# A change to a kernel

A Trainium2 kernel in raw Bass. Each change is traced through the code before it is run; then its result is given, and at the end why.

## The inputs

From the reference program:

~~~python
kernel_name = 'mk_gnn_resnorm_d4_gnn_r8_f6b61e'
~~~

The reference program's inputs, by name, type and shape:

~~~text
x: float32 [12500, 128]
src: int32 [200000]
dst: int32 [200000]
edge_type_200: int32 [200000]
L0_gnn_W: float32 [128, 128]
L1_gnn_W1r: float32 [128, 128]
L1_gnn_W1i: float32 [128, 128]
L1_gnn_b1r: float32 [128]
L1_gnn_b1i: float32 [128]
L1_gnn_t1r: float32 []
L1_gnn_t1i: float32 []
L1_gnn_eb1r: float32 [128]
L1_gnn_eb1i: float32 [128]
L1_gnn_W2r: float32 [128, 128]
L1_gnn_W2i: float32 [128, 128]
L1_gnn_b2r: float32 [128]
L1_gnn_b2i: float32 [128]
L1_gnn_t2r: float32 []
L1_gnn_t2i: float32 []
L1_gnn_eb2r: float32 [128]
L1_gnn_eb2i: float32 [128]
L2_gnn_emb_rel: float32 [200, 128]
L2_gnn_loop_weight: float32 [128, 128]
L2_gnn_attn_fc_w: float32 [128, 384]
L2_gnn_attn_fc2_w: float32 [1, 128]
L3_gnn_W1: float32 [128, 128]
L3_gnn_b1: float32 [128]
L3_gnn_W2: float32 [128, 128]
L3_gnn_b2: float32 [128]
~~~

## The kernel

This version passes the check below. Parts that the changes do not touch are left out, as marked.

~~~python
import itertools
from contextlib import ExitStack
import numpy as np
import concourse.bass as bass
from concourse import mybir
F32 = mybir.dt.float32
BF16 = mybir.dt.bfloat16
I32 = mybir.dt.int32
U32 = mybir.dt.uint32
ALU = mybir.AluOpType
ACT = mybir.ActivationFunctionType
AX = mybir.AxisListType
P = 128
NODES, EDGES, D = 12500, 200000, 128
# ... lines 15 to 18 left out
EDGE_ROWS = -(-EDGES // P)
STEPS = EDGE_ROWS + NODE_TILES - 1
STEP_GROUPS = -(-STEPS // P)
STEP_COLS = STEP_GROUPS * P
QUARTER = STEP_COLS // 4
FAR = 1 << 20
DEG = 2 * EDGES // NODES
LANE = DEG * P
LANE_BITS = LANE.bit_length() - 1
# ... lines 28 to 32 left out
LOAD_COLS = EDGES // LOAD_PARTS
PIECES = 3
AW = 132
A_DEN, A_NMAX, A_SDST = D, D + 1, D + 2
GATHER_WORDS = 2048
GATHER_SLOTS = 14
ATTENTION_SLOTS = 2 * GATHER_SLOTS
STEP_SLOTS = 8
TILE_SLOTS = 8
# ... lines 42 to 44 left out
MASK = 2.0 ** 100
# ... lines 46 to 52 left out
TURN_BANKS = LANE // (4 * P)
# ... lines 54 to 59 left out
GROUPS = LANE // P
GROUP_COLS = 4 * NODE_TILES
HOT_GROUPS = 4
DENSE = 58
GATHERED = NODE_TILES - DENSE
SECOND = 21
DENSE2 = NODE_TILES - SECOND
BUILT = DENSE2 - DENSE
ROUND = DENSE * GROUPS
DENSE_LEAD = GROUPS + 2
HOT_AHEAD = DENSE_LEAD + HOT_GROUPS + 1
ACCS, LANES, SECOND_LANES = 4, 4, 3
LAPS = DEG // ACCS
FIRST_SLOT, SECOND_SLOT = NODE_TILES * SPLIT_COLS + GROUPS * GROUP_COLS, NODE_TILES * SPLIT_COLS
# ... lines 74 to 79 stand in the diff
    def up(self):
        self.n += 1
        return 1
class Rings:
    def __init__(self, sems, passes):
        self.sems, self.slots, self.base, self.sizes = sems, {}, {}, {}
        used = [0] * len(sems)
        for name, slots, sizes in passes:
            self.slots[name], self.base[name], self.sizes[name] = slots, list(used), sizes
            for i, size in enumerate(sizes):
                used[i % slots] += size
    def slot(self, name, i):
        return i % self.slots[name]
    def landed(self, name, i):
        s = self.slot(name, i)
        return self.sems[s], 16 * (self.base[name][s] + sum(self.sizes[name][s:i + 1:self.slots[name]]))
def weave(main, side, main_total, side_total, after=0):
# ... lines 97 to 116 left out
def due(now, hop, total, stride):
    item, early = divmod(now - hop, stride)
    return item if not early and 0 <= item < total else None
def sort_table():
    table, buffer, done, turns, turned = [], 0, 0, 0, False
    def stage(distance, run):
        nonlocal buffer, done, turned
        table.append(("stage", distance, run, buffer, done, turns, turned))
        buffer, done, turned = 1 - buffer, done + (2 if run >= LANE else 4), False
    def turn():
        nonlocal buffer, turns, turned
        table.extend(("turn", b, 0, buffer, done, turns, turned) for b in range(TURN_BANKS))
        buffer, turns, turned = 1 - buffer, turns + 1, True
    def rescale(bit):
        nonlocal done, turned
        table.append(("rescale", bit, 0, buffer, done, turns, turned))
        done, turned = done + 1, False
    for k in range(1, SORT_BITS + 1):
        if k > LANE_BITS:
            turn()
            for j in range(k - 1, LANE_BITS - 1, -1):
                stage(1 << (j - LANE_BITS), (1 << (k - LANE_BITS)) if k < SORT_BITS else LANE)
# ... lines 139 to 142 left out
        for j in range(min(k, LANE_BITS) - 1, -1, -1):
            stage(1 << j, (1 << k) if k < LANE_BITS else LANE)
        if signed:
            rescale(k - LANE_BITS)
    return table, buffer, done, turns
# ... lines 148 to 182 left out
def program(nc, stack, a, out):
    def sb(name, shape, dt=F32):
        return stack.enter_context(nc.sbuf_tensor(name, shape, dt))
    def sem(name):
        return stack.enter_context(nc.semaphore(name))
    arena = sb("arena", [P, ACC_WORDS + NODE_TILES * D])
    acc, x_all = arena[:, 0:ACC_WORDS], arena[:, ACC_WORDS:]
    keys_all = sb("keys", [P, 2 * LANE])
    keys = [keys_all[:, 0:LANE], keys_all[:, LANE:]]
    window_idx = sb("window_idx", [P, DEG * NODE_TILES], U32)
    step_data = sb("step_data", [P, 3 * STEP_COLS])
    src_idx, dst_local = step_data[:, 0:STEP_COLS].bitcast(U32), step_data[:, STEP_COLS:2 * STEP_COLS]
    tile_row = step_data[0:1, 2 * STEP_COLS:].bitcast(I32)
    edge_type = sb("edge_type", [P, STEP_COLS], BF16)
    gather_ring = sb("gather_ring", [P, GATHER_WORDS])
    onehot = sb("onehot", [P, STEP_SLOTS, P])
    ident = sb("ident", [P, P])
    iota_row = sb("iota_row", [P, P])
    ones = sb("ones", [P, P])
    ident_half = sb("ident_half", [P, P], BF16)
    iota_half = sb("iota_half", [P, P], BF16)
# ... lines 204 to 209 left out
    small = sb("small", [P, TILE_SLOTS, 16])
    step_small = sb("step_small", [P, STEP_SLOTS, 8])
# ... lines 212 to 233 left out
    bank_all = [stack.enter_context(nc.psum_tensor(f"bank{i}", [P, 512], F32)) for i in range(8)]
    pass_bank, tile_bank = bank_all[0:4], bank_all[4:8]
# ... lines 236 to 246 left out
    step_rows = scratch_table("step_rows", (P, 3 * STEP_COLS), F32)
# ... lines 248 to 256 left out
    counts = [a_[:, at:at + COUNT_WORDS].bitcast(BF16).rearrange("p (w h) -> p w h", h=NODE_TILES)
              for a_, at in ((arena, 0), (keys_all, 2 * LANE - COUNT_WORDS))]
# ... lines 259 to 262 left out
    high_iota_int = arena[:, LANE:LANE + GROUP_COLS].bitcast(I32)
    quad_int = arena[:, LANE + GROUP_COLS:LANE + GROUP_COLS + 1].bitcast(I32)
    quad_base = small[:, TILE_SLOTS - 1, 0:1]
    digits = small[:, 4:6, :].rearrange("p s c -> p (s c)").bitcast(I32)
# ... lines 267 to 274 left out
    high_hot = [[a_[:, i * HOT_GROUPS * GROUP_COLS // 2:(i + 1) * HOT_GROUPS * GROUP_COLS // 2].bitcast(
        BF16).rearrange("p (g e) -> p g e", e=GROUP_COLS) for i in range(2)] for a_ in (keys_all, gather_ring)]
# ... lines 277 to 283 left out
    pieces_many = keys[1][:, 0:TILE_SLOTS * SPLIT_COLS].bitcast(BF16).rearrange(
        "p (s r k c) -> p s r k c", s=TILE_SLOTS, r=2, k=PIECES)
    rest_many = keys[1][:, TILE_SLOTS * SPLIT_COLS:].rearrange("p (s c) -> p s c", c=2 * D)
    score_all = inv_deg
    edge_score = keys[0][:, 0:STEPS]
    picked = window_idx[:, DEG * GATHERED:DEG * GATHERED + STEPS].bitcast(F32)
    edge_coef, edge_norm = edge_score, window_idx[:, 0:STEPS].bitcast(F32)
# ... lines 291 to 293 left out
    consts_made = sem("pool_constants_made")
    prep_vector = Tally(sem("vector_prep_steps"))
    prep_products = sem("tensor_prep_products")
    prep_copies = sem("scalar_prep_copies")
    evolved = sem("scalar_evolution_steps")
    bounds_landed = sem("boundary_rows_landed")
    edges_landed = [sem(f"edge_rows_landed{i}") for i in range(2)]
    x_loaded = sem("x_loaded")
# ... lines 302 to 308 stand in the diff
    step_added = sem("step_added")
    sort_stepped = sem("sort_steps")
    sort_turned = sem("sort_transposes")
    sort_copied = sem("sort_turns_copied")
    deg_stepped = sem("degree_steps")
    deg_rooted = sem("degree_rooted")
    tile_a = sem("tile_first_product")
    tile_a_copied = sem("tile_first_copied")
# ... lines 317 to 367 left out
    norms_made = sem("source_norms_made")
    mean_rows_set = sem("mean_rows_set")
    coefs_made = sem("coefficients_made")
    a_coefs = sem("attention_coefficients_kept")
    conv_lines = sem("convolution_line_made")
    conv_messages = sem("convolution_message_made")
    score_steps = sem("score_split_steps")
    a_hot = sem("attention_edges_hot")
# ... lines 376 to 382 stand in the diff
    a_max = sem("attention_running_max")
    a_alpha = sem("attention_rescale")
    a_kept = sem("attention_max_kept")
    a_weight = sem("attention_weight_made")
    a_weight_turned = sem("attention_weight_turned")
    a_weight_copied = sem("attention_weight_copied")
    a_summed = sem("attention_step_summed")
    a_added = sem("attention_step_added")
# ... lines 391 to 397 left out
    s_int = scratch[:, 0:STEP_COLS].bitcast(I32)
    j_row = scratch[:, STEP_COLS:2 * STEP_COLS]
    passed = scratch[:, 2 * STEP_COLS:3 * STEP_COLS]
    spare = 3 * STEP_COLS
# ... lines 402 to 414 left out
    times = small[:, TILE_SLOTS - 2, 0:4]
# ... lines 416 to 418 left out
    offs_next, first, last, n_steps, some = take(1), take(1), take(1), take(1), take(1)
# ... lines 420 to 424 left out
    ev = small[:, TILE_SLOTS - 1, 0:16]
    pair_src = keys[1][0:LOAD_PARTS, 0:LOAD_COLS].bitcast(I32)
    pair_dst = keys[1][0:LOAD_PARTS, LOAD_COLS:2 * LOAD_COLS].bitcast(I32)
# ... lines 428 to 437 left out
    high_store, low_store = (keys[0][0:LOAD_PARTS, at:at + HIST_SLOTS * HIST_COLS * w // 2].bitcast(BF16).rearrange(
        "p (s c w) -> p s c w", s=HIST_SLOTS, c=HIST_COLS) for at, w in ((0, NODE_TILES), (2 * LANE // 4, P)))
# ... lines 440 to 459 left out
    def hist_vector(e):
        for i in range(HIST_GROUPS):
# ... lines 462 to 464 left out
            for of, to, width, made in ((high_half, high_store, NODE_TILES, hist_high),
                                        (low_half, low_store, P, hist_low))[0:1 if far(i) else 2]:
                e.tensor_tensor(to[:, s, :, :],
                                of[:, cols].rearrange("p (c o) -> p c o", o=1).to_broadcast(
                                    [LOAD_PARTS, HIST_COLS, width]),
                                iota_half[0:LOAD_PARTS, 0:width].rearrange("p (o w) -> p o w", o=1).to_broadcast(
                                    [LOAD_PARTS, HIST_COLS, width]), ALU.is_equal).then_inc(made)
# ... lines 472 to 477 left out
    def hist_scalar(e):
        for i in range(HIST_GROUPS):
            if far(i):
# ... lines 481 to 483 left out
                for c in range(HIST_COLS):
                    at = i * HIST_COLS + c
                    e.activation(to[:, c, :], iota_half[0:LOAD_PARTS, :], ACT.Abs, bias=low_digit[:, at:at + 1],
                                 scale=-1.0).then_inc(hist_far)
                e.wait_ge(hist_far, HIST_COLS * FARS[i + 1])
                e.activation(to, to, ACT.Relu, bias=ones[0:LOAD_PARTS, 0:1], scale=-1.0).then_inc(hist_near)
# ... lines 490 to 529 left out
    def prep_pool_program(e):
# ... lines 531 to 542 left out
        e.iota(s_int, pattern=[[1, STEP_COLS]], base=0, channel_multiplier=0).then_inc(consts_made)
# ... lines 544 to 555 left out
    def prep_vector_program(e):
# ... lines 557 to 562 left out
        own().tensor_copy(iota_half[:, :], row_int).then_inc(n.sem, n.up())
        own().tensor_copy(ident_half[:, :], ident[:, :]).then_inc(n.sem, n.up())
# ... lines 565 to 573 left out
        own().tensor_reduce(whole, below, AX.X, ALU.add).then_inc(n.sem, n.up())
# ... lines 575 to 577 left out
        for part, halves_ in ((7, (high_half,)), (P - 1, (low_half, low_digit))):
            own().tensor_scalar(hist_int, pair_src, part, None,
                                ALU.logical_shift_right if part == 7 else ALU.bitwise_and).then_inc(n.sem, n.up())
# ... lines 581 to 585 left out
        own().tensor_reduce(in_row, row_below, AX.X, ALU.add).then_inc(n.sem, n.up())
# ... lines 587 to 592 left out
        own().tensor_copy(first, as_int).then_inc(n.sem, n.up())
# ... lines 594 to 597 left out
        own().tensor_tensor(n_steps, last, first, ALU.subtract).then_inc(n.sem, n.up())
# ... lines 599 to 602 left out
        own().tensor_tensor(row_base, first, step_end, ALU.subtract).then_inc(n.sem, n.up())
# ... lines 604 to 641 left out
        own().memset(keys[0][:, :], KEY_PAD).then_inc(n.sem, n.up())
        for half, (node, nbr) in enumerate(((pair_src, pair_dst), (pair_dst, pair_src))):
            part = key_bits[:, half * LOAD_COLS:(half + 1) * LOAD_COLS]
            own().tensor_scalar(part, node, NODE_BITS, KEY_BIAS, ALU.logical_shift_left,
                                ALU.bitwise_or).then_inc(n.sem, n.up())
            own().tensor_tensor(part, part, nbr, ALU.bitwise_or).then_inc(n.sem, n.up())
# ... lines 648 to 653 left out
    def prep_tensor_program(e):
# ... lines 655 to 671 left out
        for g in range(STEP_GROUPS):
# ... lines 673 to 675 left out
            for k in range(3):
                e.transpose(tile_bank[2 + s][:, k * P:(k + 1) * P], edge_rows_f[s][:, k * P:(k + 1) * P],
                            ident[:, :]).then_inc(made)
# ... lines 679 to 684 left out
        for source, rows, n in ((raw_w["L0_gnn_W"], P, 1), (raw_w["L1_gnn_W1r"], P, 1), (raw_w["L1_gnn_W1i"], P, 1),
# ... lines 686 to 689 left out
            e.transpose(tile_bank[1][:, 0:rows], source, ident[0:rows, 0:rows]).then_inc(made)
# ... lines 691 to 698 left out
    def prep_scalar_program(e):
# ... lines 700 to 702 left out
        for rows, targets in ((P, ((w0T[:, :], 1.0),)), (P, ((w1T[:, 0:D], 1.0),)), (P, ((w1T[:, D:], 1.0),)),
# ... lines 704 to 708 left out
            for to, scale in targets:
                e.activation(to, tile_bank[1][:, 0:rows], ACT.Copy, scale=scale).then_inc(prep_copies)
        e.wait_ge(prep_products, PE_EDGES_END + N_TURNS + 3)
        e.activation(loop_w[:, D:D + 2], tile_bank[1][:, 256:258], ACT.Copy).then_inc(prep_copies)
        e.activation(small[:, 0, 0:1], tile_bank[1][:, 258:259], ACT.Copy).then_inc(prep_copies)
        e.wait_ge(prep_copies, N_TURN_COPIES + 2)
        e.activation(rel_cols, ones[:, :], ACT.Copy, scale=small[:, 0, 0:1]).then_inc(prep_copies)
        e.wait_ge(prep_products, PE_REL)
        e.activation(rel_score[:, :], tile_bank[1][:, 260:260 + RELATIONS], ACT.Copy).then_inc(prep_copies)
# ... lines 718 to 726 left out
        A, B, Q, C, S, SA, CA, TMP, U, POS, NEG, K = range(12)
# ... lines 728 to 788 left out
    def evo_scalar(e):
        B, Q, SA, CA, TMP, K = (ev[:, i:i + 1] for i in (1, 2, 5, 6, 7, 11))
        for layer in range(2):
# ... lines 792 to 796 left out
            e.activation(Q, B, ACT.Exp, scale=-2.0).then_inc(evolved)
# ... lines 798 to 816 left out
    SUM_COLS, SUMS = D + 4, D + 2
    HOT_LEAD, ADD_LAG = 5, 2
    N_SUM_BANKS = len(pass_bank)
    def attention_row(j):
        s = j % ATTENTION_SLOTS
        room = gather_ring if s < GATHER_SLOTS else keys_all[:, STEP_COLS:]
        at = (s % GATHER_SLOTS) * ROW_COLS
        return room[:, at:at + T3W]
# ... lines 825 to 835 left out
    def sum_scalar(e, lap_):
        for i in range(-HOT_LEAD, STEPS + ADD_LAG):
            j = i + HOT_LEAD
            if j < STEPS:
                h = onehot[:, j % STEP_SLOTS, :]
                if j >= STEP_SLOTS:
                    e.wait_ge(step_summed, lap_ * STEPS + j - STEP_SLOTS + 1)
                e.activation(h, iota_row[:, :], ACT.Abs, bias=dst_local[:, j:j + 1], scale=-1.0).then_inc(hot_made)
                e.wait_ge(hot_made, 2 * (lap_ * STEPS + j) + 1)
                e.activation(h, h, ACT.Relu, bias=ones[:, 0:1], scale=-1.0).then_inc(hot_made)
            yield
    def sum_tensor(e, name, lap_):
        e.wait_ge(ring_ones, (lap_ + 1) * GATHER_SLOTS)
        for i in range(-HOT_LEAD, STEPS + ADD_LAG):
            if 0 <= i < STEPS:
                e.wait_ge(hot_made, 2 * (lap_ * STEPS + i + 1))
                e.wait_ge(*rings.landed(name, i))
                if i >= N_SUM_BANKS:
                    e.wait_ge(step_added, lap_ * STEPS + i - N_SUM_BANKS + 1)
                e.matmul(pass_bank[i % N_SUM_BANKS][:, 0:SUMS], onehot[:, i % STEP_SLOTS, :],
                         ring_at(rings.slot(name, i), SUM_COLS, SUMS), start=True, stop=True).then_inc(step_summed)
            yield
    class Registers:
# ... lines 859 to 862 left out
        def parts(self, e, j, *columns):
            if j % self.N == 0:
                n = min(self.N, STEP_COLS - j)
                e.load(self.regs[0:n], tile_row[0:1, j:j + n])
            scale, rows = (2, acc[:, :].bitcast(BF16)) if self.halves else (1, acc)
            value = e.snap(self.regs[j % self.N], min_val=0, max_val=NODE_TILES * AW)
            if self.halves:
                value = e.snap(value * scale, min_val=0, max_val=scale * NODE_TILES * AW)
            return [rows[:, lo:scale * NODE_TILES * AW + hi][:, bass.ds(value, hi - lo)] for lo, hi in columns]
    def sum_vector(e, name, lap_, regs):
        for s in range(rings.slots[name]):
            e.memset(ring_at(s, SUM_COLS, SUMS)[:, SUMS - 1:SUMS], 1.0).then_inc(ring_ones)
        for i in range(-HOT_LEAD, STEPS + ADD_LAG):
            j = i - ADD_LAG
            if j >= 0:
                part, = regs.parts(e, j, (0, SUMS))
# ... lines 879 to 881 left out
                e.tensor_tensor(part, part, pass_bank[j % N_SUM_BANKS][:, 0:SUMS], ALU.add).then_inc(step_added)
# ... lines 883 to 886 left out
        for what, arg, run, buffer, done, turns, turned in SORT:
# ... lines 888 to 894 left out
                    e.wait_ge(prep_vector.sem, mark["keys"])
# ... lines 896 to 936 left out
        for what, b, _, buffer, done, turns, _ in SORT:
# ... lines 938 to 965 left out
        for what, b, _, buffer, done, turns, _ in SORT:
# ... lines 967 to 996 left out
        before = sum(d * len(range(t % slots, NODE_TILES, n)) if t % slots < n else 0 for n, d in stages)
# ... lines 998 to 1021 left out
        for now in ends0():
# ... lines 1023 to 1046 left out
    def finish0_scalar(e):
        e.wait_ge(deg_stepped, 2)
        e.activation(norm_dst[:, :], norm_dst[:, :], ACT.Sqrt).then_inc(deg_rooted)
        for now in ends0():
# ... lines 1051 to 1072 left out
            if (t := due(now, 3, NODE_TILES, 2)) is not None:
                e.wait_ge(tile_b, t + 1)
                e.activation(narrow_many[:, t % 8, :], bank_all[t % 8][:, P:2 * P], ACT.Relu,
                             scale=inv_deg[:, t:t + 1]).then_inc(tile_b_out)
# ... lines 1077 to 1083 left out
        for now in ends0():
# ... lines 1085 to 1099 left out
    def finish0_sync(e):
        for t in range(NODE_TILES + 2):
# ... lines 1102 to 1105 left out
            if t >= 2:
                i = t - 2
                e.wait_ge(piece_made[4], i + 1)
                for r in range(2):
                    e.dma_start(split_rows[r][:, i * SPLIT_COLS:(i + 1) * SPLIT_COLS].rearrange(
                        "p (k c) -> p k c", k=PIECES), pieces_many[:, i % 8, r, :, :]).then_inc(piece_stored[i % 8], 16)
# ... lines 1112 to 1124 left out
    def hot_vector(e, b):
# ... lines 1126 to 1129 left out
        if g == 0:
            entries, first = (entries_late, DENSE) if late else (entries_first, 0)
# ... lines 1132 to 1143 left out
        if i == 0:
            if c >= 2:
                e.wait_ge(built, HOT_GROUPS * (c - 1))
            e.tensor_tensor(
# ... lines 1148 to 1150 left out
                ALU.is_equal).then_inc(lows_made)
        e.tensor_scalar(highs[:, i, :], high_iota, high_code[t % 2][:, g:g + 1], None, ALU.is_equal).then_inc(highs_made)
# ... lines 1153 to 1160 left out
    def count_scalar(e, b):
        t, g = divmod(b, GROUPS)
        e.wait_ge(built, b + 1)
        e.activation(counts[t % 2][:, 4 * g:4 * g + 4, :],
                     count_bank[b % 4][:, 0:GROUP_COLS].rearrange("p (q h) -> p q h", q=4), ACT.Copy).then_inc(counted)
# ... lines 1166 to 1188 left out
    def first_gpsimd(e):
        e.wait_ge(steps_saved, 32)
        for lane, j, r, _ in lane_rounds(GATHERED, LANES):
            if r:
                e.wait_ge(*lane_landed("first", LANES, j, r - 1))
# ... lines 1194 to 1204 left out
        for now in range(-DENSE_LEAD, FIRST_END):
# ... lines 1206 to 1233 left out
    def first_vector(e):
# ... lines 1235 to 1237 left out
        for now in range(-HOT_AHEAD, FIRST_END):
# ... lines 1239 to 1252 left out
            if (due_ := ending(now, 0)) is not None:
# ... lines 1254 to 1267 left out
                else:
                    j = t - DENSE
                    e.wait_ge(*lane_landed("first", LANES, j, LAPS - 1))
# ... lines 1271 to 1325 left out
    def first_scalar(e):
# ... lines 1327 to 1331 left out
        for now in range(-DENSE_LEAD, FIRST_END):
# ... lines 1333 to 1358 left out
            if (due_ := ending(now, 9)) is not None:
                q, t = due_
                e.wait_ge(tile_a, lap(1, q))
                e.activation(turned_few[:, q % 4, :], end_bank[q % 2][:, 0:2 * D], ACT.Copy).then_inc(tile_a_copied)
# ... lines 1363 to 1366 left out
            if (due_ := ending(now, 25)) is not None:
# ... lines 1368 to 1371 left out
                e.activation(piece_few[:, q % 4, 0:D], narrow_few[:, q % 4, :], ACT.Copy).then_inc(piece_made[0])
            if (due_ := ending(now, 31)) is not None:
                q, t = due_
                e.wait_ge(piece_made[1], lap(1, q))
                e.activation(piece_few[:, q % 4, D:2 * D], wide_few[:, q % 4, re], ACT.Copy).then_inc(piece_made[2])
            if (due_ := ending(now, 37)) is not None:
                q, t = due_
                e.wait_ge(piece_made[3], lap(1, q))
                e.activation(piece_few[:, q % 4, 2 * D:], wide_few[:, q % 4, re], ACT.Copy).then_inc(piece_made[4])
            yield
    def first_tensor(e):
        e.wait_ge(tile_end, NODE_TILES)
        for now in range(-DENSE_LEAD, FIRST_END):
# ... lines 1385 to 1404 left out
            if (due_ := ending(now, 7)) is not None:
# ... lines 1406 to 1411 left out
                e.transpose(bank[:, im], o[:, im], ident[:, :]).then_inc(tile_a)
# ... lines 1413 to 1419 left out
    def rel_vector(e):
# ... lines 1421 to 1426 left out
        own().memset(edge_score, 0.0).then_inc(n.sem, n.up())
        for r in range(RELATIONS):
            own().tensor_scalar(picked, edge_type[:, 0:STEPS], float(r), rel_score[:, r:r + 1], ALU.is_equal,
                                ALU.mult).then_inc(n.sem, n.up())
            own().tensor_tensor(edge_score, edge_score, picked, ALU.add).then_inc(n.sem, n.up())
# ... lines 1432 to 1453 left out
    def window2_vector(e):
        for now in range(SECOND_END):
# ... lines 1456 to 1461 left out
            if (due_ := ending2(now, 0)) is not None:
# ... lines 1463 to 1478 left out
                else:
                    j = t - DENSE2
                    rows = next_lanes[:, j % SECOND_LANES, :]
                    e.wait_ge(*lane_landed("second", SECOND_LANES, j, LAPS - 1))
                    e.tensor_tensor(rows[:, 0:2 * D], rows[:, 0:2 * D], rows[:, 2 * D:], ALU.add).then_inc(dense_added)
                    e.wait_ge(dense_added, ADDS * q + 1)
                    e.tensor_tensor(v, rows[:, 0:D], own, ALU.add).then_inc(dense_added)
                    e.wait_ge(dense_added, ADDS * q + 2)
                    e.tensor_tensor(v, rows[:, D:2 * D], v, ALU.add).then_inc(dense_added)
            if (due_ := ending2(now, 2)) is not None:
                q, t = due_
                e.wait_ge(dense_added, ADDS * q + 3)
                e.bn_stats(small[:, q % 4, 0:6], narrow_few[:, q % 4, :]).then_inc(ln_stats)
# ... lines 1492 to 1498 left out
            if (due_ := ending2(now, 13)) is not None:
                q, t = due_
                s = q % 4
                product, row = end_part(q, D + 2), wide_few[:, s, :]
# ... lines 1503 to 1505 left out
                e.memset(row[:, D:D + 1], 1.0).then_inc(tile_c)
                e.tensor_copy(row[:, D + 1:D + 2], product[:, D:D + 1]).then_inc(tile_c_copied)
                e.tensor_copy(row[:, D + 2:T3W], edge_values[:, t, :]).then_inc(tile_d)
                e.tensor_tensor(turned_few[:, s, P:], row[:, 0:D], product[:, 0:D], ALU.add).then_inc(mix_steps)
                e.tensor_copy(score_all[:, t:t + 1], product[:, D + 1:D + 2]).then_inc(tile_d_out)
            yield
    def window2_scalar(e):
# ... lines 1513 to 1517 left out
        for now in range(SECOND_END):
# ... lines 1519 to 1531 left out
            if (due_ := ending2(now, 9)) is not None:
                q = due_[0]
                e.wait_ge(tile_a, lap(2, q))
                e.activation(turned_few[:, q % 4, 0:P], end_part(q, P), ACT.Copy).then_inc(tile_a_copied)
    def window2_tensor(e):
        e.wait_ge(sums_made, NODE_TILES)
        e.wait_ge(tile_c_copied, lap(1, NODE_TILES - 1))
        for now in range(SECOND_END):
# ... lines 1540 to 1551 left out
            if (due_ := ending2(now, 8)) is not None:
# ... lines 1553 to 1557 left out
                e.transpose(end_part(q, P), wide_few[:, q % 4, 0:D], ident[:, :]).then_inc(tile_a)
# ... lines 1559 to 1563 left out
    def window2_sync(e):
        e.wait_ge(tile_end, lap(1, NODE_TILES - 1))
        e.dma_start(step_data[:, 0:2 * STEP_COLS], step_rows[:, 0:2 * STEP_COLS]).then_inc(steps_back, 16)
# ... lines 1567 to 1587 left out
        e.dma_start(step_data[0:1, 2 * STEP_COLS:], step_rows[0:1, 2 * STEP_COLS:]).then_inc(steps_back, 16)
# ... lines 1589 to 1593 left out
    def sums_vector(e):
        rows = acc.rearrange("p (t c) -> p t c", c=AW)[:, 0:NODE_TILES, :]
        parts = acc.bitcast(BF16).rearrange("p (t c) -> p t c", c=2 * AW)[:, 0:NODE_TILES,
                                                                          2 * A_SDST:2 * A_SDST + PIECES]
# ... lines 1598 to 1601 left out
        e.memset(rows[:, :, A_NMAX:A_NMAX + 1], NO_MAX).then_inc(score_steps)
        e.tensor_copy(parts[:, :, 0], score_all[:, :]).then_inc(score_steps)
        e.wait_ge(score_steps, 3)
        e.tensor_tensor(score_all[:, :], score_all[:, :], parts[:, :, 0], ALU.subtract).then_inc(score_steps)
        e.wait_ge(score_steps, 4)
        e.tensor_copy(parts[:, :, 1], score_all[:, :]).then_inc(score_steps)
        e.wait_ge(score_steps, 5)
        e.tensor_tensor(score_all[:, :], score_all[:, :], parts[:, :, 1], ALU.subtract).then_inc(score_steps)
        e.wait_ge(score_steps, 6)
# ... lines 1611 to 1742 stand in the diff
                e.activation(step_small[:, s, 3:4], nmax, ACT.Exp, bias=step_small[:, s, 2:3],
                             scale=-1.0).then_inc(a_alpha)
                e.wait_ge(a_alpha, j + 1)
                e.activation(nmax, step_small[:, s, 2:3], ACT.Identity).then_inc(a_kept)
# ... lines 1747 to 1753 stand in the diff
    first_column = keys[1][:, 3 * TILE_SLOTS * D:3 * TILE_SLOTS * D + P]
    def ends3(hops):
        return range(NODE_TILES + hops)
    HOPS3 = 8
    VALUES = 5
    def finish3_vector(e):
        rows_acc = acc[:, 0:NODE_TILES * AW].rearrange("p (t c) -> p t c", c=AW)
        dens = rows_acc[:, :, A_DEN]
        e.wait_ge(a_added, STEPS)
# ... lines 1763 to 1772 left out
        for now in ends3(HOPS3):
# ... lines 1774 to 1779 left out
            if (t := due(now, 2, NODE_TILES, 1)) is not None:
                s = t % 8
                v, row = result_many[:, s, :], own_many[:, s, :]
                e.wait_ge(own3[s], 16 * (t // 8 + 1))
                e.wait_ge(tile_d, lap(3, t))
                e.scalar_tensor_tensor(v, row, alone[:, t:t + 1], v, ALU.mult, ALU.add).then_inc(ln_in)
                e.wait_ge(ln_in, lap(2, t))
                e.bn_stats(small[:, s, 0:6], v).then_inc(ln_stats)
# ... lines 1788 to 1805 left out
    def finish3_tensor(e):
        e.wait_ge(ln_out, lap(2, 0))
        e.wait_ge(a_added, STEPS)
        e.transpose(bank_all[0][:, 0:P], x_tile(0), ident[:, :]).then_inc(first_turned)
        e.wait_ge(first_made, 2)
        e.matmul(bank_all[0][:, P:2 * P], first_column, l3w1[:, :], start=True, stop=True).then_inc(first_turned)
    def finish3_scalar(e):
        for now in ends3(HOPS3):
            if now == 7:
                e.wait_ge(first_turned, 1)
                e.activation(small[:, 0, 13:14], bank_all[0][:, 0:1], ACT.Copy).then_inc(first_made)
                e.wait_ge(first_made, 1)
                e.activation(first_column, ones[:, :], ACT.Copy, scale=small[:, 0, 13:14]).then_inc(first_made)
                e.wait_ge(first_turned, 2)
                e.activation(first_row[:, :], bank_all[0][:, P:2 * P], ACT.Copy).then_inc(first_made)
            if (t := due(now, 4, NODE_TILES, 1)) is not None:
                norm_std(e, 2, t, t % 8)
    CONV_SLOTS, CONV_LAG = 8, 4
    lines, messages = (gather_ring[:, i * CONV_SLOTS * D:(i + 1) * CONV_SLOTS * D].rearrange(
        "p (s c) -> p s c", s=CONV_SLOTS) for i in range(2))
    def conv_gpsimd(e):
        for j in range(STEPS):
            if j >= CONV_SLOTS:
                e.wait_ge(step_summed, STEPS + j - CONV_SLOTS + 1)
            e.tensor_scalar(onehot[:, j % CONV_SLOTS, :], iota_row[:, :], dst_local[:, j:j + 1], None,
# ... lines 1831 to 1837 stand in the diff
                if j >= CONV_SLOTS:
                    e.wait_ge(conv_messages, j - CONV_SLOTS + 1)
                e.scalar_tensor_tensor(lines[:, j % CONV_SLOTS, :], first_row[:, :], edge_coef[:, j:j + 1], l3b1[:, :],
                                       ALU.mult, ALU.add).then_inc(conv_lines)
            if now >= CONV_LAG:
                j = now - CONV_LAG
                part, = regs.parts(e, j, (0, D))
                if j == 0:
# ... lines 1846 to 1849 left out
                e.tensor_tensor(part, part, bank_all[j % CONV_SLOTS][:, 0:D], ALU.add).then_inc(step_added)
    def conv_scalar(e):
        for j in range(STEPS):
# ... lines 1853 to 1855 left out
            e.activation(messages[:, j % CONV_SLOTS, :], lines[:, j % CONV_SLOTS, :], ACT.Relu,
                         scale=edge_norm[:, j:j + 1]).then_inc(conv_messages)
    def conv_tensor(e):
        e.wait_ge(first_made, 3)
        for j in range(STEPS):
# ... lines 1861 to 1864 left out
            e.matmul(bank_all[j % CONV_SLOTS][:, 0:D], onehot[:, j % CONV_SLOTS, :], messages[:, j % CONV_SLOTS, :],
                     start=True, stop=True).then_inc(step_summed)
    HOPS4 = 10
    def finish4_vector(e):
        e.wait_ge(step_added, 2 * STEPS)
        for now in ends3(HOPS4):
# ... lines 1871 to 1876 left out
            if (t := due(now, 4, NODE_TILES, 1)) is not None:
# ... lines 1878 to 1882 left out
                e.bn_stats(small[:, s, 0:6], v).then_inc(ln_stats)
            if (t := due(now, 3, NODE_TILES, 1)) is not None:
# ... lines 1885 to 1887 left out
                e.scalar_tensor_tensor(narrow_many[:, t % 8, :], bank_all[t % 8][:, P:2 * P], norm_dst[:, t:t + 1],
                                       l3b2[:, :], ALU.mult, ALU.add).then_inc(tile_end)
    def finish4_scalar(e):
        for now in ends3(HOPS4):
            if (t := due(now, 6, NODE_TILES, 1)) is not None:
                norm_std(e, 3, t, t % 8)
            if (t := due(now, 1, NODE_TILES, 1)) is not None:
                e.wait_ge(tile_a, lap(3, t))
                e.activation(turned_many[:, t % 8, 0:P], bank_all[t % 8][:, 0:P], ACT.Copy).then_inc(tile_a_copied)
    def finish4_tensor(e):
        e.wait_ge(step_added, 2 * STEPS)
        e.wait_ge(first_made, 3)
        for now in ends3(HOPS4):
            if (t := due(now, 2, NODE_TILES, 1)) is not None:
                e.wait_ge(tile_a_copied, lap(3, t))
                e.matmul(bank_all[t % 8][:, P:2 * P], turned_many[:, t % 8, 0:P], l3w2[:, :],
                         start=True, stop=True).then_inc(tile_b)
            if (t := due(now, 0, NODE_TILES, 1)) is not None:
                if t >= 8:
                    e.wait_ge(row_stored[t % 8], stored(STORES4, t - 8, 8))
                e.transpose(bank_all[t % 8][:, 0:P], acc_part(t, 0, D), ident[:, :]).then_inc(tile_a)
# ... lines 1909 to 1914 left out
    def vector(e):
        prep_vector_program(e)
        regs = Registers(e, "sum_tile")
        weave(sum_vector(e, "mean", 0, regs), itertools.chain(evo_vector(e), sort_vector(e)), STEPS, EVO_STAGES + SORT_STAGES)
# ... lines 1919 to 1925 left out
        attention_vector(e, regs, Registers(e, "late_tile"))
        finish3_vector(e)
        conv_vector(e, regs)
# ... lines 1929 to 1987 left out
def kernel(**inputs):
# ... lines 1989 to 1993 left out
    rows = [np.concatenate([np.asarray(inputs[n]), np.full((fill,), v, np.int32)]).reshape(EDGE_ROWS, P)
# ... lines 1995 to 2003 left out
~~~

## The check

Each version is built for the chip and then run in the instruction-level simulator with its race detector on. The run must end, and the outputs must be finite and agree with the reference within bounds. A version can fail by a data race, a semaphore race, a deadlock, NaN or inf, wrong values, a read of memory that it has not written, or a refusal by the build. The simulator fills memory that was never written with NaN and refuses most reads of bytes that still belong to an earlier tile.

## Change 1, to the kernel above

~~~diff
--- before.py
+++ after.py
@@ -74,6 +74,8 @@
 END_SPACING, END_HOPS, END2_HOPS = 12, 44, 16
 EARLY_RELATIONS = 110
 DRAWN = 7
+DRAWS = -(-STEPS // DRAWN)
+HOT_SLOTS = 2 * STEP_SLOTS
 class Tally:
     def __init__(self, sem):
         self.sem, self.n = sem, 0
@@ -302,7 +304,8 @@
     gathered = [sem(f"gather_landed{i}") for i in range(GATHER_SLOTS)]
     rings = Rings(gathered, (("mean", GATHER_SLOTS, [1] * STEPS), ("first", LANES, [ACCS] * GATHERED * LAPS),
                              ("second", SECOND_LANES, [ACCS] * SECOND * LAPS),
-                             ("attention", GATHER_SLOTS, [1] * STEPS)))
+                             ("attention", ATTENTION_SLOTS // DRAWN,
+                              [min(DRAWN, STEPS - g * DRAWN) for g in range(DRAWS)])))
     ring_ones = sem("ring_ones_set")
     hot_made = sem("onehot_made")
     step_summed = sem("step_summed")
@@ -376,7 +379,7 @@
     a_turned = sem("attention_hot_turned")
     a_nodes = sem("attention_nodes_hot")
     a_score = sem("attention_dst_score")
-    a_logit = sem("attention_logit_steps")
+    a_logit = sem("attention_drawn_logit_steps")
     a_masked = sem("attention_logit_masked")
     a_logit_turned = sem("attention_logit_turned")
     a_top = sem("attention_step_max")
@@ -1611,132 +1614,144 @@
         e.tensor_copy(parts[:, :, 2], score_all[:, :]).then_inc(score_steps)
     ACC_READY = 7
     ring_words = STEP_SLOTS * P
-    logit, weightT, weight = (keys[1][:, i * ring_words:(i + 1) * ring_words].rearrange(
-        "p (s e) -> p s e", s=STEP_SLOTS) for i in range(3))
-    edges_hot, nodes_hot = (keys[1][:, 3 * ring_words + i * ring_words // 2:][:, 0:ring_words // 2].bitcast(
-        BF16).rearrange("p (s e) -> p s e", s=STEP_SLOTS) for i in range(2))
+    attention_room = keys_all[:, LANE - ring_words // 2:]
+    logit, weightT, weight = (attention_room[:, i * ring_words:(i + 1) * ring_words].rearrange(
+        "p (s e) -> p s e", s=STEP_SLOTS) for i in range(1, 4))
+    edges_hot = attention_room[:, 0:ring_words].bitcast(BF16).rearrange("p (s e) -> p s e", s=HOT_SLOTS)
+    nodes_hot = attention_room[:, 4 * ring_words:].bitcast(BF16).rearrange("p (s e) -> p s e", s=STEP_SLOTS)
     ROW_COLS = T3W + 5
-    HOPS = 16
+    HOPS = 28
+    DRAW_STEPS = 4
+    drawn = small[:, 0:4, 0:DRAWN]
     def steps_due():
         return range(2 * STEPS + HOPS)
-    def turned_part(s):
-        return bank_all[s][:, 0:P]
-    def turned_half(s):
-        return bank_all[s][:, 0:P // 2].bitcast(BF16)
-    def dst_score(s):
-        return bank_all[s][:, 2 * P + 8:2 * P + 9]
-    def step_sums(s):
-        return bank_all[s][:, P:P + D + 1]
+    HALF_BANKS, LATE_BANKS = 2, 5
+    def turned_half(j):
+        return bank_all[j % HALF_BANKS][:, 0:P // 2].bitcast(BF16)
+    def dst_scores(n):
+        return bank_all[HALF_BANKS][:, 0:PIECES * n].rearrange("p (s k) -> p s k", k=PIECES)
+    def turned_part(j):
+        return bank_all[HALF_BANKS + 1 + j % LATE_BANKS][:, 0:P]
+    def step_sums(j):
+        return bank_all[HALF_BANKS + 1 + j % LATE_BANKS][:, P:P + D + 1]
     def attention_gpsimd(e):
         e.wait_ge(dense_done, DENSE_ALL)
         wait_stored(e, STORES2, 4)
         e.wait_ge(steps_back, 32)
         for j in range(STEPS):
-            if j >= GATHER_SLOTS:
-                e.wait_ge(a_logit, 2 * (j - GATHER_SLOTS + 1))
             if j >= ATTENTION_SLOTS:
                 e.wait_ge(a_summed, j - ATTENTION_SLOTS + 1)
                 e.wait_ge(a_coefs, 2 * ((j - ATTENTION_SLOTS) // DRAWN + 1))
             e.indirect_dma_start(attention_row(j), None, attention_rows,
                                  bass.IndirectOffsetOnAxis(src_idx[:, j:j + 1], 0),
                                  bounds_check=None).then_inc(
-                rings.landed("attention", j)[0], 16)
+                rings.landed("attention", j // DRAWN)[0], 16)
+    def draw_vector(e, g):
+        first, end = g * DRAWN, min((g + 1) * DRAWN, STEPS)
+        n, slot, done = end - first, first % ATTENTION_SLOTS, DRAW_STEPS * g
+        room = gather_ring if slot < GATHER_SLOTS else keys_all[:, STEP_COLS:]
+        rows = room[:, slot % GATHER_SLOTS * ROW_COLS:][:, 0:n * ROW_COLS].rearrange("p (s c) -> p s c", c=ROW_COLS)
+        l = drawn[:, g % 4, 0:n]
+        e.wait_ge(a_score, end)
+        if g >= 4:
+            e.wait_ge(a_masked, (g - 3) * DRAWN)
+        e.tensor_reduce(l, dst_scores(n), AX.X, ALU.add).then_inc(a_logit)
+        e.wait_ge(*rings.landed("attention", g))
+        e.tensor_copy(edge_norm[:, first:end], rows[:, :, D + 3]).then_inc(a_coefs)
+        e.wait_ge(a_logit, done + 1)
+        e.tensor_tensor(l, l, edge_score[:, first:end], ALU.add).then_inc(a_logit)
+        e.wait_ge(a_logit, done + 2)
+        e.tensor_tensor(l, l, rows[:, :, D + 1], ALU.add).then_inc(a_logit)
+        e.tensor_copy(edge_coef[:, first:end], rows[:, :, D + 2]).then_inc(a_coefs)
+        e.wait_ge(a_logit, done + 3)
+        e.scalar_tensor_tensor(l, l, 0.01, l, ALU.mult, ALU.max).then_inc(a_logit)
     def attention_vector(e, regs, late_regs):
         e.wait_ge(score_steps, ACC_READY)
         e.wait_ge(steps_back, 32)
         e.wait_ge(rel_steps.sem, mark["rel_end"])
         for now in steps_due():
-            if (j := due(now, 15, STEPS, 2)) is not None:
+            if (j := due(now, 27, STEPS, 2)) is not None:
                 s = j % STEP_SLOTS
                 part, = late_regs.parts(e, j, (0, D + 1))
                 e.wait_ge(a_summed, j + 1)
                 e.wait_ge(a_alpha, j + 1)
                 if j:
                     e.wait_ge(a_added, j)
-                e.scalar_tensor_tensor(part, part, step_small[:, s, 3:4], step_sums(s), ALU.mult,
+                e.scalar_tensor_tensor(part, part, step_small[:, s, 3:4], step_sums(j), ALU.mult,
                                        ALU.add).then_inc(a_added)
-            if (j := due(now, 8, STEPS, 2)) is not None:
+            if (j := due(now, 20, STEPS, 2)) is not None:
                 s = j % STEP_SLOTS
                 nmax, = regs.parts(e, j, (A_NMAX, A_NMAX + 1))
                 e.wait_ge(a_top, j + 1)
                 if j:
                     e.wait_ge(a_kept, j)
                 e.tensor_tensor(step_small[:, s, 2:3], nmax, step_small[:, s, 1:2], ALU.min).then_inc(a_max)
-            if (j := due(now, 7, STEPS, 2)) is not None:
+            if (j := due(now, 19, STEPS, 2)) is not None:
                 s = j % STEP_SLOTS
                 e.wait_ge(a_logit_turned, j + 1)
-                e.tensor_reduce(step_small[:, s, 1:2], turned_part(s), AX.X, ALU.max, negate=True).then_inc(a_top)
-            if (j := due(now, 6, STEPS, 2)) is not None and (j % DRAWN == DRAWN - 1 or j == STEPS - 1):
-                first = j // DRAWN * DRAWN
-                slot = first % ATTENTION_SLOTS
-                room = gather_ring if slot < GATHER_SLOTS else keys_all[:, STEP_COLS:]
-                rows = room[:, slot % GATHER_SLOTS * ROW_COLS:][:, 0:(j + 1 - first) * ROW_COLS]
-                e.wait_ge(a_logit, 2 * (j + 1))
-                rows = rows.rearrange("p (s c) -> p s c", c=ROW_COLS)
-                e.tensor_copy(edge_coef[:, first:j + 1], rows[:, :, D + 2]).then_inc(a_coefs)
-                e.tensor_copy(edge_norm[:, first:j + 1], rows[:, :, D + 3]).then_inc(a_coefs)
-            if (j := due(now, 5, STEPS, 2)) is not None:
-                s = j % STEP_SLOTS
-                e.wait_ge(a_logit, 2 * (j + 1))
-                e.tensor_scalar(logit[:, s, :], edges_hot[:, s, :], -MASK, step_small[:, s, 0:1], ALU.add,
-                                ALU.min).then_inc(a_masked)
-            if (j := due(now, 4, STEPS, 2)) is not None:
-                s = j % STEP_SLOTS
-                l = step_small[:, s, 0:1]
-                row = attention_row(j)
-                e.wait_ge(a_score, j + 1)
-                e.wait_ge(*rings.landed("attention", j))
-                e.scalar_tensor_tensor(l, dst_score(s), edge_score[:, j:j + 1], row[:, D + 1:D + 2], ALU.add,
-                                       ALU.add).then_inc(a_logit)
-                e.wait_ge(a_logit, 2 * j + 1)
-                e.scalar_tensor_tensor(l, l, 0.01, l, ALU.mult, ALU.max).then_inc(a_logit)
-            if (j := due(now, 0, STEPS, 2)) is not None:
-                s = j % STEP_SLOTS
+                e.tensor_reduce(step_small[:, s, 1:2], turned_part(j), AX.X, ALU.max, negate=True).then_inc(a_top)
+            if (j := due(now, 17, STEPS, 2)) is not None:
+                s, g = j % STEP_SLOTS, j // DRAWN
+                e.wait_ge(a_logit, DRAW_STEPS * (g + 1))
                 if j >= STEP_SLOTS:
                     e.wait_ge(a_added, j - STEP_SLOTS + 1)
-                e.tensor_scalar(edges_hot[:, s, :], iota_half[:, :], dst_local[:, j:j + 1], 2 * MASK, ALU.is_equal,
-                                ALU.mult).then_inc(a_hot)
+                e.tensor_scalar(logit[:, s, :], edges_hot[:, j % HOT_SLOTS, :], -MASK,
+                                drawn[:, g % 4, j % DRAWN:j % DRAWN + 1], ALU.add, ALU.min).then_inc(a_masked)
+            if (j := due(now, 4, STEPS, 2)) is not None and (j % DRAWN == DRAWN - 1 or j == STEPS - 1):
+                draw_vector(e, j // DRAWN)
+            if (j := due(now, 0, STEPS, 2)) is not None:
+                if j >= STEP_SLOTS:
+                    e.wait_ge(a_score, j - STEP_SLOTS + 1)
+                if j >= HOT_SLOTS:
+                    e.wait_ge(a_masked, j - HOT_SLOTS + 1)
+                e.tensor_scalar(edges_hot[:, j % HOT_SLOTS, :], iota_half[:, :], dst_local[:, j:j + 1], 2 * MASK,
+                                ALU.is_equal, ALU.mult).then_inc(a_hot)
     def attention_tensor(e, regs):
         e.wait_ge(score_steps, ACC_READY)
         e.wait_ge(steps_back, 32)
         for now in steps_due():
-            if (j := due(now, 14, STEPS, 2)) is not None:
+            if (j := due(now, 26, STEPS, 2)) is not None:
                 s = j % STEP_SLOTS
                 row = attention_row(j)
                 e.wait_ge(a_weight_copied, j + 1)
-                e.matmul(step_sums(s), weight[:, s, :], row[:, 0:D + 1], start=True, stop=True).then_inc(a_summed)
-            if (j := due(now, 11, STEPS, 2)) is not None:
+                e.matmul(step_sums(j), weight[:, s, :], row[:, 0:D + 1], start=True, stop=True).then_inc(a_summed)
+            if (j := due(now, 23, STEPS, 2)) is not None:
                 s = j % STEP_SLOTS
                 e.wait_ge(a_weight, j + 1)
-                e.transpose(turned_part(s), weightT[:, s, :], ident[:, :]).then_inc(a_weight_turned)
-            if (j := due(now, 6, STEPS, 2)) is not None:
+                e.transpose(turned_part(j), weightT[:, s, :], ident[:, :]).then_inc(a_weight_turned)
+            if (j := due(now, 18, STEPS, 2)) is not None:
                 s = j % STEP_SLOTS
                 e.wait_ge(a_masked, j + 1)
-                e.transpose(turned_part(s), logit[:, s, :], ident[:, :]).then_inc(a_logit_turned)
+                if j >= LATE_BANKS:
+                    e.wait_ge(a_added, j - LATE_BANKS + 1)
+                e.transpose(turned_part(j), logit[:, s, :], ident[:, :]).then_inc(a_logit_turned)
             if (j := due(now, 3, STEPS, 2)) is not None:
-                s = j % STEP_SLOTS
-                parts = regs.parts(e, j, *((2 * A_SDST + i, 2 * A_SDST + i + 1) for i in range(PIECES)))
+                s, g = j % STEP_SLOTS, j // DRAWN
+                parts, = regs.parts(e, j, (2 * A_SDST, 2 * A_SDST + PIECES))
                 e.wait_ge(a_nodes, j + 1)
-                e.matmul(dst_score(s), nodes_hot[:, s, :], parts[0], start=True, stop=False)
-                e.matmul(dst_score(s), nodes_hot[:, s, :], parts[1], start=False, stop=False)
-                e.matmul(dst_score(s), nodes_hot[:, s, :], parts[2], start=False, stop=True).then_inc(a_score)
+                if g and j % DRAWN == 0:
+                    e.wait_ge(a_logit, DRAW_STEPS * (g - 1) + 1)
+                e.matmul(dst_scores(DRAWN)[:, j % DRAWN, :], nodes_hot[:, s, :], parts, start=True,
+                         stop=True).then_inc(a_score)
             if (j := due(now, 1, STEPS, 2)) is not None:
                 s = j % STEP_SLOTS
                 e.wait_ge(a_hot, j + 1)
-                e.transpose(turned_half(s), edges_hot[:, s, :], ident_half[:, :]).then_inc(a_turned)
+                if j >= HALF_BANKS:
+                    e.wait_ge(a_nodes, j - HALF_BANKS + 1)
+                e.transpose(turned_half(j), edges_hot[:, j % HOT_SLOTS, :], ident_half[:, :]).then_inc(a_turned)
     def attention_scalar(e, regs):
         e.wait_ge(score_steps, ACC_READY)
         e.wait_ge(steps_back, 32)
         for now in steps_due():
-            if (j := due(now, 12, STEPS, 2)) is not None:
+            if (j := due(now, 24, STEPS, 2)) is not None:
                 s = j % STEP_SLOTS
                 e.wait_ge(a_weight_turned, j + 1)
-                e.activation(weight[:, s, :], turned_part(s), ACT.Copy).then_inc(a_weight_copied)
-            if (j := due(now, 10, STEPS, 2)) is not None:
+                e.activation(weight[:, s, :], turned_part(j), ACT.Copy).then_inc(a_weight_copied)
+            if (j := due(now, 22, STEPS, 2)) is not None:
                 s = j % STEP_SLOTS
                 e.wait_ge(a_max, j + 1)
-                e.activation(weightT[:, s, :], turned_part(s), ACT.Exp, bias=step_small[:, s, 2:3]).then_inc(a_weight)
-            if (j := due(now, 9, STEPS, 2)) is not None:
+                e.activation(weightT[:, s, :], turned_part(j), ACT.Exp, bias=step_small[:, s, 2:3]).then_inc(a_weight)
+            if (j := due(now, 21, STEPS, 2)) is not None:
                 s = j % STEP_SLOTS
                 nmax, = regs.parts(e, j, (A_NMAX, A_NMAX + 1))
                 e.wait_ge(a_max, j + 1)
@@ -1747,7 +1762,7 @@
             if (j := due(now, 2, STEPS, 2)) is not None:
                 s = j % STEP_SLOTS
                 e.wait_ge(a_turned, j + 1)
-                e.activation(nodes_hot[:, s, :], turned_half(s), ACT.Copy, scale=0.5 / MASK).then_inc(a_nodes)
+                e.activation(nodes_hot[:, s, :], turned_half(j), ACT.Copy, scale=0.5 / MASK).then_inc(a_nodes)
     inv_den, alone, some_in = (keys[1][:, i * NODE_TILES:(i + 1) * NODE_TILES] for i in range(3))
     own_many, result_many = (keys[1][:, (1 + i) * TILE_SLOTS * D:(2 + i) * TILE_SLOTS * D].rearrange(
         "p (s c) -> p s c", s=TILE_SLOTS) for i in range(2))
@@ -1831,7 +1846,7 @@
                             ALU.is_equal).then_inc(hot_made)
     def conv_vector(e, regs):
         e.wait_ge(first_made, 3)
-        e.wait_ge(a_coefs, 2 * -(-STEPS // DRAWN))
+        e.wait_ge(a_coefs, 2 * DRAWS)
         for now in range(STEPS + CONV_LAG):
             if now < STEPS:
                 j = now
~~~

### Trace

1. The diff, in order.
 - Constants: DRAWS and HOT_SLOTS are added.
 - Rings: "attention" goes from 14 slots of one gather to 4 slots of up to 7 gathers. a_logit only changes its string name.
 - Buffers: logit, weightT, weight and edges_hot (now 16 slots) move; nodes_hot is only respelled. `drawn` is laid in small.
 - PSUM: banks 0-1 for half transposes, bank 2 for scores, banks 3-7 for logits and sums.
 - attention_gpsimd loses its a_logit wait and uses the group semaphore.
 - draw_vector is new.
 - Hops in vector, tensor and scalar shift. Three accumulating matmuls become one three-column matmul.
 - conv_vector's count is respelled.

2. Constants. NODE_TILES is 98, EDGE_ROWS 1563, STEPS 1660, STEP_COLS 1664, LANE 4096. DRAWS = ceil(1660/7) = 238; draw 237 holds only j=1659. Its size is min(7, 1660-1659) = 1, matching the single gather. The final a_coefs is 476 = 2*DRAWS.

3. Space. attention_room starts at 4096-512 = 3584 and has 4608 words. edges_hot takes 0..1024 (2048 bf16 = 16*128), logit 1024..2048, weightT 2048..3072, weight 3072..4096, nodes_hot 4096..4608. The printed `D + 2:T3W` with columns D+2 and D+3 read suggests T3W=132, so ROW_COLS=137. Fourteen rows take 1918 words: 1664..3582 in keys_all, below 3584, and inside gather_ring's 2048. edge_score ends at 1660. Nothing overlaps.

4. Does a group semaphore count stay exact? Draw 0 waits base+112 on semaphore 0, and draw 4 adds to the same semaphore. Gather j=28 first waits a_summed 1 and a_coefs 2. Both draw-0 copies sit after `e.wait_ge(*rings.landed("attention", g))`, so all seven gathers had landed before any draw-4 increment. j=35 waits a_coefs 4, for draw 1. The last, j=1659, waits a_coefs 2*(1631//7+1) = 468, for draw 233, also semaphore slot 1 (237%4=1). The Trainium skill's DMA page warns about sharing a semaphore in flight; here the wait is for the whole group, so no partial count is used.

5. Gather overwrite. Row readers are the two copies, the D+1 add and the sum matmul. a_summed(j-27) covers the matmul; that matmul lies behind a_masked, which lies behind a_logit 4(g+1), covering the add. a_coefs covers the copies.

6. The removed a_logit wait. Gathers 14..27 may now write keys_all 1664..3582 before attention_vector begins. What lived there? counts[1] begins at 8192-COUNT_WORDS; a table of 128*98 bf16 is 6272 words, so from 1920. The dense products read it, and `e.wait_ge(dense_done, DENSE_ALL)` stands ahead of the gathers. The placement of the window-two row buffers is left out; those still live beside counts[1] cannot share 1920 upward. No printed line conflicts.

7. draw_vector aliases. edge_coef is edge_score. The add reading edge_score raises a_logit to done+2, and `e.wait_ge(a_logit, done + 2)` precedes the edge_coef copy. Each in-place step of l has its own wait at done+1, +2, +3. Masking waits 4(g+1), past the last one. Arithmetic: score sum + edge_score + column D+1, then max(0.01*l, l), as before.

8. drawn reuse. small[:, 0:4, 0:7] fits the 8x16 layout. Draw 4 overwrites slot 0 after a_masked 7, i.e. j=0..6 masked; draw 237 waits 234*7 = 1638, the end of draw 233. small[:, 0, 13:14] is outside it, and finish3's bn_stats come after a_added STEPS.

9. Score bank 2. Scores for j=0..6 write columns 3j..3j+2, at most 21. Each has start=True, which clears bits and not data by the Trainium skill's PSUM page; no column accumulates across matmuls, so earlier columns survive. The right side is halves 260..262 in a row of 264, exactly the three pieces. Both operands are bf16. The reduce waits a_score `end`; PE at j=7 (g=1) waits a_logit 1, the reduce of draw 0; at j=14 it waits 5, the reduce of draw 1. PE and Vector never meet in the bank. For n=1 the shapes are [P,1,3] to [P,1].

10. Banks 0-1. The transpose at j=2 waits a_nodes 1, so Scalar has finished bank 0. Banks 3-7: the logit transpose at j=5 waits a_added 1. Within one j the order is transpose, max, Exp, transpose, copy, matmul, add; each waits on the preceding count, so the two readers are separated as well. j=1659 uses bank 3+4 = 7.

11. SBUF slots. edges_hot j=16 waits a_masked 1 and a_score 9; the mask reader and the PE transpose reader are closed. nodes_hot j=8: Scalar waits a_turned 9, which follows a_hot 9, issued after a_score 1. logit j=8 waits a_added 1, which also covers weightT, weight and step_small column 3. Column 2 is guarded by a_kept.

12. Does the schedule cycle? Draw g stands at now=14g+16. Its last score is at 14g+15, and its first mask at 14g+17. The next draw's first score is at 14g+17. Hot j at 2j needs the mask of j-16 at 2j-15 and the score of j-8 at 2j-13. Transpose j at 2j+18 needs the add of j-5 at 2j+17, which needs the sum at 2j+16. The gather of 7g+6 needs the sum of j-28 at 14g-18. Every dependency between hops points to an earlier now. The range is 3348; the last due is 3318+27 = 3345.

13. Afterwards. The finish3 buffers in keys[1] now overlap other attention arrays. Vector and PE wait a_added STEPS first. The own3 load's wait is left out, and its region formerly held weightT, so it already had to wait for late attention work; no verdict rests there.

14. Weighing. Counts, slots and banks close. The riskiest new access is the early gather into keys_all 1664..3582, closed by `e.wait_ge(dense_done, DENSE_ALL)` as far as printed. Second is reuse of score bank 2, closed by `e.wait_ge(a_logit, DRAW_STEPS * (g - 1) + 1)`. The forecast is that it passes.

Verdict before the run: it passes the check (chance of passing: 84 in 100).

### Result

The version passed the check. It also gave the right result on a Trainium2 chip.

## Why change 1 passed

A near version failed with a data race:

~~~text
PsumBankConflict: PSUM bank conflict (core 0): Activation READ(bank0) and the earlier PE WRITE(bank0) both use PSUM bank 0, partitions 0-31, and nothing orders them: the earlier instruction is PE instruction #26218 and engine Activation is only synchronized with PE instructions through #26217.
Prior Instruction I-168067 :  PE Matmult wait:S[attention_logit_masked]>=1 out=[dt.float32@bank0_set:[[512, 128], [1, 128]]] in=[dt.float32@ident_set:[[128, 128], [1, 128]], dt.float32@keys_set+4608:[[8192, 128], [1, 128]]] start_tensor_calc=True stop_tensor_calc=True is_transpose=True tile_size=(128, 128) tile_position=(0, 0)  update:S[attention_logit_turned]++1
[cut]
~~~

From that version to this one (the hunks that bear on the fault; 4 others are left out):

~~~diff
--- before.py
+++ after.py
@@ -1626,12 +1626,13 @@
     def steps_due():
         return range(2 * STEPS + HOPS)
-    def turned_part(s):
-        return bank_all[s][:, 0:P]
-    def turned_half(s):
-        return bank_all[s][:, 3 * P:3 * P + P // 2].bitcast(BF16)
-    def dst_scores(g, n):
-        return bank_all[g % 8][:, 2 * P + 8:2 * P + 8 + PIECES * n].rearrange("p (s k) -> p s k", k=PIECES)
-    def step_sums(s):
-        return bank_all[s][:, P:P + D + 1]
+    HALF_BANKS, LATE_BANKS = 2, 5
+    def turned_half(j):
+        return bank_all[j % HALF_BANKS][:, 0:P // 2].bitcast(BF16)
+    def dst_scores(n):
+        return bank_all[HALF_BANKS][:, 0:PIECES * n].rearrange("p (s k) -> p s k", k=PIECES)
+    def turned_part(j):
+        return bank_all[HALF_BANKS + 1 + j % LATE_BANKS][:, 0:P]
+    def step_sums(j):
+        return bank_all[HALF_BANKS + 1 + j % LATE_BANKS][:, P:P + D + 1]
     def attention_gpsimd(e):
         e.wait_ge(dense_done, DENSE_ALL)
@@ -1714,23 +1715,29 @@
                 row = attention_row(j)
                 e.wait_ge(a_weight_copied, j + 1)
-                e.matmul(step_sums(s), weight[:, s, :], row[:, 0:D + 1], start=True, stop=True).then_inc(a_summed)
+                e.matmul(step_sums(j), weight[:, s, :], row[:, 0:D + 1], start=True, stop=True).then_inc(a_summed)
             if (j := due(now, 23, STEPS, 2)) is not None:
                 s = j % STEP_SLOTS
                 e.wait_ge(a_weight, j + 1)
-                e.transpose(turned_part(s), weightT[:, s, :], ident[:, :]).then_inc(a_weight_turned)
+                e.transpose(turned_part(j), weightT[:, s, :], ident[:, :]).then_inc(a_weight_turned)
             if (j := due(now, 18, STEPS, 2)) is not None:
                 s = j % STEP_SLOTS
                 e.wait_ge(a_masked, j + 1)
-                e.transpose(turned_part(s), logit[:, s, :], ident[:, :]).then_inc(a_logit_turned)
+                if j >= LATE_BANKS:
+                    e.wait_ge(a_added, j - LATE_BANKS + 1)
+                e.transpose(turned_part(j), logit[:, s, :], ident[:, :]).then_inc(a_logit_turned)
             if (j := due(now, 3, STEPS, 2)) is not None:
                 s, g = j % STEP_SLOTS, j // DRAWN
                 parts, = regs.parts(e, j, (2 * A_SDST, 2 * A_SDST + PIECES))
                 e.wait_ge(a_nodes, j + 1)
-                e.matmul(dst_scores(g, DRAWN)[:, j % DRAWN, :], nodes_hot[:, s, :], parts, start=True,
+                if g and j % DRAWN == 0:
+                    e.wait_ge(a_logit, DRAW_STEPS * (g - 1) + 1)
+                e.matmul(dst_scores(DRAWN)[:, j % DRAWN, :], nodes_hot[:, s, :], parts, start=True,
                          stop=True).then_inc(a_score)
             if (j := due(now, 1, STEPS, 2)) is not None:
                 s = j % STEP_SLOTS
                 e.wait_ge(a_hot, j + 1)
-                e.transpose(turned_half(s), edges_hot[:, j % HOT_SLOTS, :], ident_half[:, :]).then_inc(a_turned)
+                if j >= HALF_BANKS:
+                    e.wait_ge(a_nodes, j - HALF_BANKS + 1)
+                e.transpose(turned_half(j), edges_hot[:, j % HOT_SLOTS, :], ident_half[:, :]).then_inc(a_turned)
     def attention_scalar(e, regs):
         e.wait_ge(score_steps, ACC_READY)
@@ -1756,5 +1763,5 @@
                 s = j % STEP_SLOTS
                 e.wait_ge(a_turned, j + 1)
-                e.activation(nodes_hot[:, s, :], turned_half(s), ACT.Copy, scale=0.5 / MASK).then_inc(a_nodes)
+                e.activation(nodes_hot[:, s, :], turned_half(j), ACT.Copy, scale=0.5 / MASK).then_inc(a_nodes)
     inv_den, alone, some_in = (keys[1][:, i * NODE_TILES:(i + 1) * NODE_TILES] for i in range(3))
     own_many, result_many = (keys[1][:, (1 + i) * TILE_SLOTS * D:(2 + i) * TILE_SLOTS * D].rearrange(
~~~

The weakest place is PSUM. With `HOPS = 28`, early half transposes for later steps run beside late work for earlier ones. `turned_half(j)` keeps halves in banks 0 and 1. `turned_part(j)` and `step_sums(j)` use `HALF_BANKS + 1 + j % LATE_BANKS`, banks 3 to 7, and scores keep bank 2.

The near version placed halves and logits of slot s in the same `bank_all[s]`. The message names the PE transpose waiting `attention_logit_masked` 1, so j=0, into bank 0 at now=18. The Activation read is likely the nodes copy for j=8, also at now=18. Its `e.wait_ge(a_turned, j + 1)` covers PE only through the half transpose issued at now=17, which fits PE #26217; the logit transpose is #26218, and nothing orders it with the read. Disjoint columns did not help: the PSUM skill page and the message both judge by bank and partitions.

Within the new groups, reuse is ordered by `e.wait_ge(a_nodes, j - HALF_BANKS + 1)`, `e.wait_ge(a_added, j - LATE_BANKS + 1)` and `e.wait_ge(a_logit, DRAW_STEPS * (g - 1) + 1)`. What happens without any one of these waits is not run.

The trace in hindsight. The forecast was right. Step 10 decides it: halves sit in banks 0-1, late work in banks 3-7, and both groups are reused only behind a wait; step 9 does the same for bank 2. Step 3 took T3W=132 from the columns read, since its definition is left out; the message's `keys_set+4608` confirms the start of logit, 3584+1024. Step 6 rested on left-out buffer placements and step 13 on a left-out load wait; the passing run settles both for this build. Step 14 ranked the early gather first, while the near run shows that the bank split was the tighter spot.

To carry over. When a pipeline is deepened so that early work of a later step overlaps late work of an earlier one, list for each PSUM bank every engine's accesses. Check that a wait orders each pair of accesses by two different engines in the same bank and partitions, even where the columns are disjoint.
